# A change to a kernel

A Trainium2 kernel in raw Bass. Each change is traced through the code before it is run; then its result is given, and at the end why.

## The inputs

From the reference program:

~~~python
kernel_name = 'mk_cond_resid_d1_seqx_r4_6d75ab'
_drawn_inputs = setup_inputs
def setup_inputs(seed: int=0):
    np.random.seed(seed)
    _w = jnp.asarray
    def _rec_inputs():
        import jax
        import jax.numpy as jnp
        _rk = jax.random.key(seed)
        x = -0.000125 + 0.9999 * jax.random.normal(jax.random.fold_in(_rk, 1), (4, 512, 256), jnp.float32)
        _lenS = 512 - jax.random.randint(jax.random.fold_in(_rk, 7), (4,), 0, max(1, 512 // 4) + 1, jnp.int32)
        _lenS2 = 512 - jax.random.randint(jax.random.fold_in(_rk, 8), (4,), 0, max(1, 512 // 4) + 1, jnp.int32)
        cond_1024 = -0.00493535 + 1.00056 * jax.random.normal(jax.random.fold_in(_rk, 11), (4, 256), jnp.float32)
        return (x, cond_1024)
    x, cond_1024 = _rec_inputs()
    def _L0_cond_setup():
        import jax, jax.numpy as jnp
        import numpy as np
        D = 256
        H = 256
        N = 64
        T = 128
        def _lstm(x, h0, Wx, Wh, b):
            xW = jnp.einsum('ntd,dk->tnk', x, Wx) + b
            c0 = jnp.zeros_like(h0)
            Hdim = h0.shape[1]
            def step(carry, xw_t):
                prev_h, prev_c = carry
                a = xw_t + prev_h @ Wh
                i = jax.nn.sigmoid(a[:, 0:Hdim])
                f = jax.nn.sigmoid(a[:, Hdim:2 * Hdim])
                o = jax.nn.sigmoid(a[:, 2 * Hdim:3 * Hdim])
                g = jnp.tanh(a[:, 3 * Hdim:4 * Hdim])
                next_c = f * prev_c + i * g
                next_h = o * jnp.tanh(next_c)
                return ((next_h, next_c), next_h)
            _, hs = jax.lax.scan(step, (h0, c0), xW)
            return jnp.transpose(hs, (1, 0, 2))
        key = jax.random.key(seed)
        k1, k2, k3, k4 = jax.random.split(key, 4)
        x = jax.random.normal(k1, (N, T, D), dtype=jnp.float32)
        h0 = jax.random.normal(k2, (N, H), dtype=jnp.float32)
        Wx = jax.random.normal(k3, (D, 4 * H), dtype=jnp.float32) / np.sqrt(D)
        Wh = jax.random.normal(k4, (H, 4 * H), dtype=jnp.float32) / np.sqrt(H)
        b = jnp.zeros((4 * H,), dtype=jnp.float32)
        return {'x': x, 'h0': h0, 'Wx': Wx, 'Wh': Wh, 'b': b}
    _L0_cond_all = _L0_cond_setup()
    _L0_cond_in = {k: v for k, v in _L0_cond_all.items() if k in ('Wx', 'Wh', 'b')}
    del _L0_cond_all
    return {'x': x, 'cond_1024': cond_1024, 'L0_cond_Wx': _L0_cond_in['Wx'], 'L0_cond_Wh': _L0_cond_in['Wh'], 'L0_cond_b': _L0_cond_in['b']}
def setup_inputs(seed=0):
    import zlib
    import numpy as np
    out = dict(_drawn_inputs(seed))
    spreads = {'L0_cond_b': (0.0, 0.1)}
    factors = {}
    for name, (base, spread) in spreads.items():
        noise = np.random.default_rng([zlib.crc32(name.encode()), seed]).standard_normal(out[name].shape)
        drawn = base * np.exp(spread * noise) if base else spread * noise
        out[name] = jnp.asarray(drawn.astype(out[name].dtype))
    for name, factor in factors.items():
        out[name] = (out[name] * factor).astype(out[name].dtype)
    return out
~~~

## The kernel

This version passes the check below.

~~~python
import concourse.bass as bass
from concourse import mybir
from contextlib import ExitStack
def lstm_residual_kernel(nc: bass.Bass, x: bass.AP, cond: bass.AP, w_x: bass.AP, w_h: bass.AP, bias: bass.AP,
                         out: bass.AP):
    f32 = mybir.dt.float32
    ACT = mybir.ActivationFunctionType
    ALU = mybir.AluOpType
    N, T, D = x.shape
    Q, M, R = 4, 2, 32
    QD = M * R
    STEPS = R // N
    I, F, O, G = range(4)
    NG = w_h.shape[1] // D
    W = M * R
    BF, BA, BB, BO = range(4)
    BANKS = (BF, BA, BB, BO)
    GC = len(BANKS) * W
    AB = (BA, BB)
    CHUNKS = T // STEPS
    DMA = 16
    K = 3
    WIN = R + N
    PIECES = [(b, slice(c * GC // 2, (c + 1) * GC // 2)) for b in range(M) for c in range(2)]
    FIRST_PIECE_AT = 3
    ctx = ExitStack()
    with ctx:
        def sb(name, shape):
            return ctx.enter_context(nc.sbuf_tensor(name, shape, f32))
        def ps(name, shape):
            return ctx.enter_context(nc.psum_tensor(name, shape, f32))
        def sem(name):
            return ctx.enter_context(nc.semaphore(name))
        wx_raw = sb("wx_raw", [128, M, NG * D])
        wh_raw = sb("wh_raw", [128, M, NG * D])
        wx = sb("wx", [128, M, Q, GC])
        wh = sb("wh", [128, M, Q, GC])
        bias_raw = sb("bias_raw", [128, NG, QD])
        bias_rows = sb("bias_rows", [128, GC])
        ident = sb("ident", [128, 128])
        h0_rows = sb("h0_rows", [128, QD])
        table_probe = sb("table_probe", [128, 2])
        h0_units = sb("h0_units", [128, QD])
        x_next = sb("x_next", [128, QD])
        x_units = sb("x_units", [128, QD])
        x_here = sb("x_here", [128, QD])
        x_part = sb("x_part", [128, GC])
        tanh_f = sb("tanh_f", [128, M, N])
        tanh_o = sb("tanh_o", [128, M, N])
        half_d = sb("half_d", [128, M, N])
        scan_both = sb("scan_both", [128, M, 2 * K * N])
        scan_in = [scan_both[:, m, :] for m in range(M)]
        cell = sb("cell", [128, M, N, K])
        h_pad = sb("h_pad", [128, M, (STEPS + 1) * WIN])
        h_rows = sb("h_rows", [128, QD])
        y_rows = sb("y_rows", [128, QD])
        gates = [ps(f"gates{k}", [128, 512]) for k in BANKS]
        x_acc = ps("x_acc", [128, 512])
        turned_bank = [ps(f"turned_bank{k}", [128, 512]) for k in range(3)]
        turned = [turned_bank[k][:, 0:W] for k in (0, 1, 2)] + [turned_bank[0][:, W:2 * W]]
        tanh_c = [turned_bank[AB[m]][:, W:W + N] for m in range(M)]
        wx_loaded = [sem(f"wx_loaded{b}") for b in range(M)]
        wh_loaded = [sem(f"wh_loaded{b}") for b in range(M)]
        bias_loaded = sem("bias_loaded")
        h0_loaded = sem("h0_loaded")
        zeroed = sem("zeroed")
        ident_zeroed = sem("ident_zeroed")
        ident_made = sem("ident_made")
        wx_made = sem("wx_made")
        wh_made = sem("wh_made")
        bias_made = sem("bias_made")
        h0_turned = sem("h0_turned")
        x_next_loaded = sem("x_next_loaded")
        x_turned = sem("x_turned")
        x_here_loaded = sem("x_here_loaded")
        x_acc_done = sem("x_acc_done")
        x_part_made = sem("x_part_made")
        h_turned_back = sem("h_turned_back")
        y_made = sem("y_made")
        y_stored = sem("y_stored")
        gates_done = [sem(f"gates_done{k}") for k in BANKS]
        gates_turned = [sem(f"gates_turned{k}") for k in BANKS]
        tanh_f_done = sem("tanh_f_done")
        tanh_ig_done = [sem(f"tanh_ig_done{m}") for m in range(M)]
        kept_done = sem("kept_done")
        forgotten = sem("forgotten")
        cell_done = [sem(f"cell_done{m}") for m in range(M)]
        tanh_done = [sem(f"tanh_done{m}") for m in range(M)]
        h_done = [sem(f"h_done{m}") for m in range(M)]
        block = ctx.enter_context(nc.Block())
        def columns_of(k):
            return slice(k * W, (k + 1) * W)
        def h_at(m, t):
            at = (t % STEPS + 1) * WIN
            return h_pad[:, m, at:at + N]
        def h_stationary(m, t):
            start = STEPS * WIN if t == 0 else t * R
            return h_pad[:, m, start:start + R]
        def x_quadrant(ap, t0, q):
            return ap[:, bass.ds(t0, STEPS), q * QD:(q + 1) * QD].rearrange("n t c -> t n c")
        @block.sync
        def _(sp):
            def load_weights(raw, w, loaded):
                for b in range(M):
                    for q in range(Q):
                        at = q * QD + b * R
                        sp.dma_start(raw[q * R:(q + 1) * R, b, :], w[at:at + R, :]).then_inc(loaded[b], DMA)
            load_weights(wx_raw, w_x, wx_loaded)
            for q in range(Q):
                sp.dma_start(x_next[q * R:(q + 1) * R, :], x_quadrant(x, 0, q)).then_inc(x_next_loaded, DMA)
            load_weights(wh_raw, w_h, wh_loaded)
            def load_next(chunk):
                sp.wait_ge(x_turned, chunk)
                for q in range(Q):
                    sp.dma_start(x_next[q * R:(q + 1) * R, :],
                                 x_quadrant(x, chunk * STEPS, q)).then_inc(x_next_loaded, DMA)
            def load_here(chunk):
                for q in range(Q):
                    sp.dma_start(x_here[q * R:(q + 1) * R, :],
                                 x_quadrant(x, chunk * STEPS, q)).then_inc(x_here_loaded, DMA)
            def store(chunk):
                sp.wait_ge(y_made, chunk + 1)
                for q in range(Q):
                    sp.dma_start(x_quadrant(out, chunk * STEPS, q),
                                 y_rows[q * R:(q + 1) * R, :]).then_inc(y_stored, DMA)
                sp.wait_ge(y_stored, (chunk + 1) * (Q * DMA))
            load_next(1)
            load_here(0)
            with sp.Fori(0, CHUNKS - 2) as k:
                load_next(k + 2)
                store(k)
                load_here(k + 1)
            store(CHUNKS - 2)
            load_here(CHUNKS - 1)
            store(CHUNKS - 1)
        @block.gpsimd
        def _(pool):
            nc.gpsimd.memset(ident[:], 0.0).then_inc(ident_zeroed, 1)
            pool.wait_ge(ident_zeroed, 1)
            nc.gpsimd.affine_select(out=ident[:], in_=ident[:], compare_op=ALU.not_equal, fill=1.0, base=0,
                                    pattern=[[-1, 128]], channel_multiplier=1).then_inc(ident_made, 1)
        @block.scalar
        def _(act):
            for q in range(Q):
                act.dma_start(bias_raw[q * R:(q + 1) * R, :, :],
                              bias.rearrange("(g q c) -> q g c", g=NG, q=Q)[q:q + 1, :, :].broadcast_to(
                                  [R, NG, QD])).then_inc(bias_loaded, DMA)
            act.wait_ge(zeroed, 1)
            for q in range(Q):
                act.dma_start(h0_rows[q * R:q * R + N, :], cond[:, q * QD:(q + 1) * QD]).then_inc(h0_loaded, DMA)
            nc.scalar.activation(table_probe[:, 1:2], table_probe[:, 0:1], ACT.Tanh)
            act.wait_ge(zeroed, 2)
            def of_step(k, t):
                return turned[k].rearrange("p (g c) -> p g c", g=M)[:, :, t * N:(t + 1) * N]
            with act.Fori(0, T, STEPS) as t0:
                for t in range(STEPS):
                    now = t0 + (t + 1)
                    act.wait_ge(gates_turned[BF], now)
                    nc.scalar.activation(tanh_f[:], of_step(BF, t), ACT.Tanh).then_inc(tanh_f_done, 1)
                    for m in range(M):
                        act.wait_ge(gates_turned[AB[m]], now)
                        gap = K * N - 1
                        at = K - 1
                        ig = scan_in[m][:, at:at + 2 * gap].rearrange("p (g c) -> p g c", g=2)[:, :, 0:K * (N - 1) + 1:K]
                        nc.scalar.activation(ig, of_step(AB[m], t), ACT.Tanh).then_inc(tanh_ig_done[m], 1)
                    act.wait_ge(gates_turned[BO], now)
                    nc.scalar.activation(tanh_o[:], of_step(BO, t), ACT.Tanh)
                    for m in range(M):
                        act.wait_ge(cell_done[m], now)
                        nc.scalar.activation(tanh_c[m], cell[:, m, :, K - 1], ACT.Tanh, scale=0.5).then_inc(tanh_done[m], 1)
                    nc.scalar.activation(half_d[:], cell[:, :, :, K - 1], ACT.Copy, scale=0.5).then_inc(kept_done, 1)
        @block.vector
        def _(dve):
            def permute(made, raw, factor):
                nc.vector.tensor_scalar(made[:, :, columns_of(BF)], raw[:, F, :, :], 0.5 * factor, None, ALU.mult)
                pairs = made[:, :, BA * W:(BB + 1) * W].rearrange("p q (m g r) -> p q m g r", m=M, g=2)
                for place, (gate, half) in enumerate(((G, 1.0), (I, 0.5))):
                    nc.vector.tensor_scalar(pairs[:, :, :, place, :], raw[:, gate, :, :].rearrange("p q (m r) -> p q m r", m=M),
                                            half * factor, None, ALU.mult)
                return nc.vector.tensor_scalar(made[:, :, columns_of(BO)], raw[:, O, :, :], 0.5 * factor, None, ALU.mult)
            def permute_matrix(made, raw, b, factor, loaded):
                dve.wait_ge(loaded[b], Q * DMA)
                return permute(made[:, b, :, :], raw[:, b, :].rearrange("p (g q c) -> p g q c", g=NG, q=Q), factor)
            def make_x_part(chunk):
                dve.wait_ge(x_acc_done, chunk + 1)
                nc.vector.tensor_tensor(x_part[:], x_acc[:, 0:GC], bias_rows[:], ALU.add).then_inc(x_part_made, 1)
            nc.vector.memset(table_probe[:], 0.0)
            nc.vector.memset(h0_rows[:], 0.0).then_inc(zeroed, 1)
            nc.vector.memset(half_d[:], 0.0)
            for m in range(M):
                nc.vector.memset(scan_in[m][:, 0:K * N:K], 0.0)
                nc.vector.memset(scan_in[m][:, 1:K * N:K], 1.0)
                nc.vector.memset(scan_in[m][:, K * N:2 * K * N:K], 1.0)
            nc.vector.memset(h_pad[:], 0.0).then_inc(zeroed, 1)
            for b in range(M):
                permute_matrix(wx, wx_raw, b, 1.0, wx_loaded).then_inc(wx_made, 1)
            dve.wait_ge(x_next_loaded, Q * DMA)
            nc.vector.transpose(x_units[:], x_next[:]).then_inc(x_turned, 1)
            dve.wait_ge(bias_loaded, Q * DMA)
            permute(bias_rows[:].rearrange("p (q c) -> p q c", q=1),
                    bias_raw[:].rearrange("p g (q c) -> p g q c", q=1), 1.0).then_inc(bias_made, 1)
            permute_matrix(wh, wh_raw, 0, 0.5, wh_loaded).then_inc(wh_made, 1)
            dve.wait_ge(bias_made, 1)
            make_x_part(0)
            permute_matrix(wh, wh_raw, 1, 0.5, wh_loaded).then_inc(wh_made, 1)
            dve.wait_ge(h0_loaded, Q * DMA)
            nc.vector.transpose(h0_units[:], h0_rows[:]).then_inc(h0_turned, 1)
            dve.wait_ge(h0_turned, 1)
            for m in range(M):
                nc.vector.tensor_scalar(h_at(m, -1), h0_units[:, m * R:m * R + N],
                                        2.0, None, ALU.mult).then_inc(h_done[m], 1)
            def turn_back(chunk):
                for m in range(M):
                    dve.wait_ge(h_done[m], chunk * STEPS + (STEPS + 1))
                nc.vector.transpose(h_rows[:], h_pad[:, :, WIN:].rearrange("p m (t c) -> p m t c", c=WIN)[:, :, :, 0:N]
                                    ).then_inc(h_turned_back, 1)
            def residual(chunk):
                dve.wait_ge(h_turned_back, chunk + 1)
                dve.wait_ge(x_here_loaded, (chunk + 1) * (Q * DMA))
                nc.vector.scalar_tensor_tensor(out=y_rows[:], in0=h_rows[:], scalar=0.5, in1=x_here[:],
                                               op0=ALU.mult, op1=ALU.add).then_inc(y_made, 1)
            def step(chunk, t, first, ahead):
                now = chunk * STEPS + (t + 1)
                if not first and t == 0:
                    turn_back(chunk - 1)
                if not first and t == 1:
                    residual(chunk - 1)
                if ahead and t == 2:
                    dve.wait_ge(x_next_loaded, (chunk + 2) * (Q * DMA))
                    nc.vector.transpose(x_units[:], x_next[:]).then_inc(x_turned, 1)
                if ahead and t == STEPS - 1:
                    make_x_part(chunk + 1)
                def turn(k):
                    dve.wait_ge(gates_done[k], now)
                    nc.vector.transpose(turned[k], gates[k][:, 0:W]).then_inc(gates_turned[k], 1)
                def forget():
                    dve.wait_ge(tanh_f_done, now)
                    nc.vector.scalar_tensor_tensor(out=scan_both[:, :, K * N + K - 1:2 * K * N:K], in0=tanh_f[:], scalar=1.0,
                                                   in1=half_d[:], op0=ALU.add, op1=ALU.mult).then_inc(forgotten, 1)
                def update(m):
                    dve.wait_ge(tanh_ig_done[m], now)
                    dve.wait_ge(forgotten, now)
                    nc.vector.tensor_tensor_scan(cell[:, m, :, :].rearrange("p n k -> p (n k)"), scan_in[m][:, 0:K * N],
                                                 scan_in[m][:, K * N:2 * K * N], 0.0, ALU.mult,
                                                 ALU.add).then_inc(cell_done[m], 1)
                def hidden(m):
                    dve.wait_ge(tanh_done[m], now)
                    nc.vector.scalar_tensor_tensor(out=h_at(m, t), in0=tanh_o[:, m, :], scalar=1.0,
                                                   in1=tanh_c[m], op0=ALU.add,
                                                   op1=ALU.mult).then_inc(h_done[m], 1)
                turn(BF)
                turn(BA)
                turn(BB)
                forget()
                turn(BO)
                update(0)
                update(1)
                hidden(0)
                hidden(1)
            for t in range(STEPS):
                step(0, t, True, True)
            with dve.Fori(1, CHUNKS - 1) as k:
                for t in range(STEPS):
                    step(k, t, False, True)
            for t in range(STEPS):
                step(CHUNKS - 1, t, False, False)
            turn_back(CHUNKS - 1)
            residual(CHUNKS - 1)
        @block.tensor
        def _(pe):
            def x_product(b, columns, chunk):
                opens = (b, columns) == PIECES[0]
                if opens:
                    pe.wait_ge(x_turned, chunk + 1)
                for q in range(Q):
                    last = nc.tensor.matmul(x_acc[q * R:(q + 1) * R, columns], x_units[:, b * R:(b + 1) * R],
                                            wx[:, b, q, columns], start=opens, stop=b == M - 1,
                                            tile_position=(0, q * R), skip_group_check=True)
                if (b, columns) == PIECES[-1]:
                    last.then_inc(x_acc_done, 1)
            def inject(k):
                for q in range(Q):
                    nc.tensor.matmul(gates[k][q * R:(q + 1) * R, 0:W], ident[:, q * R:(q + 1) * R],
                                     x_part[:, columns_of(k)], start=True, stop=False,
                                     tile_position=(0, q * R), skip_group_check=True)
            def step(chunk, t, ahead):
                now = chunk * STEPS + (t + 1)
                def recur(b, k):
                    for q in range(Q):
                        last = nc.tensor.matmul(gates[k][q * R:(q + 1) * R, 0:W], h_stationary(b, t),
                                                wh[:, b, q, columns_of(k)], start=False, stop=b == M - 1,
                                                tile_position=(0, q * R), skip_group_check=True)
                    return last
                pe.wait_ge(h_done[0], now)
                recur(0, BF)
                pe.wait_ge(h_done[1], now)
                recur(1, BF).then_inc(gates_done[BF], 1)
                for k in (BA, BB, BO):
                    recur(0, k)
                    recur(1, k).then_inc(gates_done[k], 1)
                if t == STEPS - 1 and ahead:
                    pe.wait_ge(x_part_made, chunk + 2)
                    for k in BANKS:
                        pe.wait_ge(gates_turned[k], now)
                        inject(k)
                if ahead and 0 <= t - FIRST_PIECE_AT < len(PIECES):
                    x_product(*PIECES[t - FIRST_PIECE_AT], chunk + 1)
            pe.wait_ge(wx_made, M)
            for piece in PIECES:
                x_product(*piece, 0)
            pe.wait_ge(ident_made, 1)
            pe.wait_ge(zeroed, 2)
            pe.wait_ge(x_part_made, 1)
            for k in BANKS:
                inject(k)
            pe.wait_ge(wh_made, M)
            with pe.Fori(0, CHUNKS - 1) as k:
                for t in range(STEPS):
                    step(k, t, True)
            for t in range(STEPS):
                step(CHUNKS - 1, t, False)
_INS = ['x', 'cond_1024', 'L0_cond_Wx', 'L0_cond_Wh', 'L0_cond_b']
def kernel(**inputs):
    import numpy as _np
    import concourse.bacc as _bacc
    from concourse import mybir as _mybir
    from concourse.bass_utils import run_bass_kernel_spmd as _run
    nc = _bacc.Bacc("TRN2", target_bir_lowering=False, num_devices=1)
    arrays, args = {}, []
    for name in _INS:
        a = _np.ascontiguousarray(inputs[name])
        arrays[f"in_{name}_dram"] = a
        args.append(nc.dram_tensor(f"in_{name}_dram", a.shape, _mybir.dt.from_np(a.dtype), kind="ExternalInput").ap())
    shape = inputs["x"].shape
    args.append(nc.dram_tensor("out_dram", shape, _mybir.dt.float32, kind="ExternalOutput").ap())
    lstm_residual_kernel(nc, *args)
    r = _run(nc, [arrays], core_ids=[0])
    return r.results[0]["out_dram"]
~~~

## The check

Each version is built for the chip and then run in the instruction-level simulator with its race detector on. The run must end, and the outputs must be finite and agree with the reference within bounds. A version can fail by a data race, a semaphore race, a deadlock, NaN or inf, wrong values, a read of memory that it has not written, or a refusal by the build. The simulator fills memory that was never written with NaN and refuses most reads of bytes that still belong to an earlier tile.

## Change 1, to the kernel above

~~~diff
--- before.py
+++ after.py
@@ -52,6 +52,7 @@
         scan_in = [scan_both[:, m, :] for m in range(M)]
         cell = sb("cell", [128, M, N, K])
         h_pad = sb("h_pad", [128, M, (STEPS + 1) * WIN])
+        zeros = sb("zeros", [128, R])
         h_rows = sb("h_rows", [128, QD])
         y_rows = sb("y_rows", [128, QD])
         gates = [ps(f"gates{k}", [128, 512]) for k in BANKS]
@@ -187,6 +188,8 @@
             nc.vector.memset(table_probe[:], 0.0)
             nc.vector.memset(h0_rows[:], 0.0).then_inc(zeroed, 1)
             nc.vector.memset(half_d[:], 0.0)
+            nc.vector.memset(zeros[:], 0.0)
+            nc.vector.memset(x_acc[:], 0.0)
             for m in range(M):
                 nc.vector.memset(scan_in[m][:, 0:K * N:K], 0.0)
                 nc.vector.memset(scan_in[m][:, 1:K * N:K], 1.0)
@@ -298,6 +301,8 @@
                 for k in (BA, BB, BO):
                     recur(0, k)
                     recur(1, k).then_inc(gates_done[k], 1)
+                nc.tensor.matmul(x_acc[0:R, GC:2 * GC], zeros[:],
+                                 wh[:, 0, 0, :], start=False, stop=True, tile_position=(0, 0), skip_group_check=True)
                 if t == STEPS - 1 and ahead:
                     pe.wait_ge(x_part_made, chunk + 2)
                     for k in BANKS:
@@ -305,6 +310,7 @@
                         inject(k)
                 if ahead and 0 <= t - FIRST_PIECE_AT < len(PIECES):
                     x_product(*PIECES[t - FIRST_PIECE_AT], chunk + 1)
+            pe.wait_ge(zeroed, 2)
             pe.wait_ge(wx_made, M)
             for piece in PIECES:
                 x_product(*piece, 0)
~~~

### Trace

1. The diff, hunk by hunk.
 - Hunk 1 adds an SBUF buffer `zeros` of [128, 32] fp32, 128 bytes per partition.
 - Hunk 2 adds two VectorE memsets: `zeros`, and all 512 columns of the PSUM bank `x_acc`.
 - Hunk 3 adds one matmul to every PE `step`, after the last `gates_done[BO]` increment. It writes `x_acc[0:32, 256:512]` with `start=False` and carries no semaphore.
 - Hunk 4 adds `pe.wait_ge(zeroed, 2)` ahead of the first x products.

2. Constants: N=4, T=512, STEPS=8, CHUNKS=64, W=64, GC=256, R=32. PSUM holds four `gates`, one `x_acc` and three `turned_bank` tensors, which is eight banks, unchanged. `x_acc` is one 2 KiB bank: columns 0:256 hold the x product and 256:512 were unused.

3. Is the new matmul legal? The stationary operand `zeros[:]` is 128 by 32, and the moving operand `wh[:, 0, 0, :]` is 128 by 256. The output is 32 partitions by 256 columns, inside one bank, and starts at partition 0, which agrees with `tile_position=(0, 0)`. The operands are SBUF fp32. Nothing here is illegal.

4. Are its inputs written? `zeros` is set before the h_pad memset that does `.then_inc(zeroed, 1)` for the second time, and PE waits for 2. `wh` is covered by `pe.wait_ge(wh_made, M)` ahead of the loop. Both inputs are finite, so the product is zero.

5. Do the memset of `x_acc` and the first x product meet? The memset precedes the second `zeroed` increment on the VectorE queue, and hunk 4 places the wait before `x_product(*piece, 0)`. Without hunk 4 that would be open; with it the pair is ordered. ACT's waits on `zeroed` at 1 and 2 keep their meaning, since neither new memset increments.

6. Could the written bits spoil the values? The Trainium skill's page on PSUM says a first matmul clears the bits of the whole bank over the quadrants it writes. The opening piece, `start=opens`, runs once per quadrant. In quadrant 0 it clears bits of columns 256:512 too, so the next added matmul overwrites with zero and later ones add zero. The added matmul sets bits only on 256:512 and opens nothing, so between pieces at t=3, 4, 5 and 6 the sums in 0:256 survive. Values stay right.

7. Who else touches the `x_acc` bank? VectorE reads it in `make_x_part`, `x_acc[:, 0:GC]`, on all quadrants. For chunk 0's part, PE stands at `pe.wait_ge(x_part_made, 1)` before any step, so that read is closed.

8. First trip, chunk 0. At t=0 to 6 the added matmul comes ahead of that step's x product, and the last piece at t=6 raises `x_acc_done` to 2. `make_x_part(1)` waits for 2, so those seven writes precede the read, TensorE matmuls completing in program order.

9. At t=7, now=8. VectorE finishes `hidden(0)` and `hidden(1)` of t=6, raising both `h_done` to 8, then enters step 7 and issues `make_x_part(1)` before any `turn`. PE at t=7 waits `h_done[0] >= 8` and `h_done[1] >= 8`, both given before that read. It then runs 32 recur matmuls and the added one. Does any wait between those make PE see the read finish? `pe.wait_ge(x_part_made, chunk + 2)` does, but it stands below the added matmul. The `gates_turned` waits are below it too. So the write of bank `x_acc`, quadrant 0, and the VectorE read of that bank and quadrant are unordered.

10. Do disjoint columns excuse it? The PSUM page states that two engines on one bank and quadrant at once collide even at disjoint columns, and asks for a guard by bank and quadrant. In time, the read starts right after `hidden(1)`, while PE still has most of 32 matmuls to run, so an actual overlap is unlikely. That is timing, not an order. A detector that follows semaphores by bank would report it.

11. Middle trip, chunk 30: the same pair at t=7, `h_done` 248 against `make_x_part(31)`. The t=0 write of the next chunk follows the `x_part_made` wait and is closed. Last chunk, 63: `ahead` is false, no `make_x_part` runs, and nothing meets the write.

12. Other failures: no wait was removed, and hunk 4's wait depends only on early memsets, so no cycle forms. Weighed together, the one fault is the unordered same-bank pair at t=7 of chunks 0 to 62. The forecast is a data race of the bank-conflict kind, first in chunk 0; the doubt is whether the detector judges by bank or by bytes and time.

Verdict before the run: it fails with a data race (chance of passing: 27 in 100).

### Result

The version failed with a data race.

~~~text
PsumBankConflict: PSUM bank conflict (core 0): PE WRITE(x_acc) and the earlier DVE READ(x_acc) both use PSUM bank 4, partitions 0-31, and nothing orders them: the earlier instruction is DVE instruction #102 and engine PE is only synchronized with DVE instructions through #101.
Prior Instruction I-518 : DVE TensorTensor wait:S[x_acc_done]>=2 out=[dt.float32@x_part_set:[[256, 128], [1, 256]]] in=[dt.float32@x_acc_set:[[512, 128], [1, 256]], dt.float32@bias_rows_set:[[256, 128], [1, 256]]] op=AluOpType.add  update:S[x_part_made]++1
Current Instruction I-1280 :  PE Matmult out=[dt.float32@x_acc_set+256:[[512, 32], [1, 256]]] in=[dt.float32@wh_set:[[2048, 128], [1, 256]], dt.float32@zeros_set:[[32, 128], [1, 32]]] start_tensor_calc=False stop_tensor_calc=True tile_size=(128, 32) tile_position=(0, 0) 
~~~

## Trying a fix

Step 9 found this fault: I-518, DVE instruction #102, is `make_x_part(1)` with its wait for 2, and I-1280 is the added matmul on bank 4, partitions 0-31. PE is synchronized only through #101. The matmul must follow the existing `x_part_made` wait.

~~~diff
--- before.py
+++ after.py
@@ -302,6 +302,4 @@
                     recur(0, k)
                     recur(1, k).then_inc(gates_done[k], 1)
-                nc.tensor.matmul(x_acc[0:R, GC:2 * GC], zeros[:],
-                                 wh[:, 0, 0, :], start=False, stop=True, tile_position=(0, 0), skip_group_check=True)
                 if t == STEPS - 1 and ahead:
                     pe.wait_ge(x_part_made, chunk + 2)
@@ -309,4 +307,6 @@
                         pe.wait_ge(gates_turned[k], now)
                         inject(k)
+                nc.tensor.matmul(x_acc[0:R, GC:2 * GC], zeros[:],
+                                 wh[:, 0, 0, :], start=False, stop=True, tile_position=(0, 0), skip_group_check=True)
                 if ahead and 0 <= t - FIRST_PIECE_AT < len(PIECES):
                     x_product(*PIECES[t - FIRST_PIECE_AT], chunk + 1)
~~~

At t=7 with `ahead`, PE now waits for `x_part_made` at `chunk + 2` before the added write, so the read has finished. At t=6 the write still precedes the piece that raises `x_acc_done`, so the next read follows it. Chunk 63 has no later read. No wait or count changes, so no new deadlock arises; the remaining risk is a second fault that the first report hid, which seems small. Chance of passing: 94 in 100.

The patched version passed the check.

The run confirms that waiting for the read before the added write cures the fault, and it shows no second one; the patched version was not run on a chip. At t=7 of chunks 0 to 62 the added matmul gives up its place ahead of the waits and injections; every other step keeps it. With the matmul left at its old place, an extra wait for `x_part_made` at `chunk + 2` just above it at t=7 of those chunks would also give the order.

## Why change 1 failed

The Trainium skill's PSUM page decides it: order engines by bank and 32-partition quadrant. Before the change, PE's next `x_acc` write was at t=3 of the next chunk, after the `x_part_made` wait.

On a chip an overlap would raise an error and may spoil data. The 28 or more matmuls still ahead of the write make overlap unlikely but not impossible (not run).

The trace in hindsight. Step 9 decided it, and step 10 supplied the bank and quadrant rule; both hold. Recounted: 32 recur matmuls, seven earlier added writes, `h_done` 248 in chunk 30, chunks 0 to 62; all hold, except that four of step 9's 32, `recur(0, BF)`, stand between its two `h_done` waits, so only 28 follow both. Step 5 is false in one sentence: without hunk 4 the pair would not be open, since `pe.wait_ge(wx_made, M)` already stands ahead of the first x product, and VectorE raises `wx_made` in permutes that follow the memset of `x_acc` on its own queue. The pair is ordered either way, so the verdict does not rest on it. Step 10's remark on timing was an estimate from issue order, and no run shows it. The result settles step 12's doubt: the checker judges by bank and partitions, and asks for an order, not for overlap in time. The pass of the patched version also agrees with steps 3, 4 and 6 on legality, the inputs and the written bits, and with step 5 that the memset is ordered, as far as the simulator goes.

To carry over. When a matmul is given spare columns of a PSUM bank that VectorE or ScalarE also uses, check at each unrolled step that its write is ordered, before or after, against each of their accesses to the same bank and quadrant, above all where PE's wait for such an access sits a few lines lower.
